# A change to a kernel

A Trainium2 kernel in raw Bass. Each change is traced through the code before it is run; then its result is given, and at the end why.

## The inputs

From the reference program:

~~~python
kernel_name = 'mk_gnn_resnorm_d2_gnn_r32_e14e48'
~~~

The reference program's inputs, by name, type and shape:

~~~text
x: float32 [3125, 64]
src: int32 [100000]
dst: int32 [100000]
edge_attr_3: float32 [100000, 3]
edge_weight1: float32 [100000, 1]
L0_gnn_Wi: float32 [128, 64]
L0_gnn_bi: float32 [128]
L0_gnn_Wq: float32 [4, 128, 128]
L0_gnn_bq: float32 [4, 128]
L0_gnn_Wk: float32 [4, 128, 128]
L0_gnn_bk: float32 [4, 128]
L0_gnn_Wv: float32 [4, 128, 128]
L0_gnn_bv: float32 [4, 128]
L0_gnn_Ws: float32 [4, 128, 128]
L0_gnn_bs: float32 [4, 128]
L0_gnn_Wbeta: float32 [4, 1, 384]
L0_gnn_ln_g: float32 [4, 128]
L0_gnn_ln_b: float32 [4, 128]
L0_gnn_W1: float32 [4, 512, 128]
L0_gnn_b1: float32 [4, 512]
L0_gnn_W2: float32 [4, 128, 512]
L0_gnn_b2: float32 [4, 128]
L0_gnn_Wo: float32 [64, 128]
L0_gnn_bo: float32 [64]
L1_gnn_mw1: float32 [144, 128]
L1_gnn_mb1: float32 [128]
L1_gnn_mw2: float32 [128, 64]
L1_gnn_mb2: float32 [64]
L1_gnn_uw1: float32 [128, 64]
L1_gnn_ub1: float32 [64]
L1_gnn_uw2: float32 [64, 64]
L1_gnn_ub2: float32 [64]
L1_gnn_ln_g: float32 [64]
L1_gnn_ln_b: float32 [64]
~~~

## The kernel

This version passes the check below. Parts that the changes do not touch are left out, as marked.

~~~python
from contextlib import ExitStack
import numpy as np
import concourse.bass as bass
from concourse import mybir
F32 = mybir.dt.float32
BF16 = mybir.dt.bfloat16
I32 = mybir.dt.int32
ALU = mybir.AluOpType
ACT = mybir.ActivationFunctionType
X = mybir.AxisListType.X
P = 128
N = 3125
E = 100000
L = 4
HEADS, DH = 8, 16
HID = HEADS * DH
NB = -(-N // P)
NPAD = NB * P
TILES = -(-E // P) + 2
PLACES = -(-E // P) + NB - 1
CH = 16
RING = 4
CHUNKS = -(-PLACES // CH)
V = CHUNKS * CH
VC = -(-V // P)
FULL, REM = CHUNKS // RING, CHUNKS % RING
G = 4
NG = CH // G
VW = DH + 1
KVW = HID + HEADS * VW
BW = 5
NI = NB // BW
NT = -(-NB // 4)
GW = BW * P
GA = BW * HEADS * VW
HALF = GW // 2
BIG = 1.0e30
START = (RING - 1) * NG + 1
NBASIS = 16
STACK = P // NBASIS
QS, BAND = 2 * HID, KVW
VEC0_W = 3 * HID
VEC1 = {"bo": 0, "mb1": 64, "mb2": 192, "ub1": 256, "ub2": 320, "g": 384, "b": 448}
# ... lines 44 to 50 stand in the diff
        def sb(name, shape, dt=F32):
            return ctx.enter_context(nc.sbuf_tensor(name, shape, dt))
        def sem(name):
            return ctx.enter_context(nc.semaphore(name))
        def sems(name, n):
            return [sem(f"{name}{k}") for k in range(n)]
        bank = [ctx.enter_context(nc.psum_tensor(f"bank{k}", [P, 512], F32)) for k in range(8)]
        kv_table = nc.dram_tensor("kv_table", [NPAD, KVW], F32, kind="Internal").ap()
        src_table = nc.dram_tensor("src_table", [NPAD, HID], F32, kind="Internal").ap()
        flat_dst = nc.dram_tensor("flat_dst", [VC * P * P + P], F32, kind="Internal").ap()
        flat_rst = nc.dram_tensor("flat_rst", [VC * P * P + P], BF16, kind="Internal").ap()
        flat_len = nc.dram_tensor("flat_len", [VC * P * P], F32, kind="Internal").ap()
        flat_rel = nc.dram_tensor("flat_rel", [3, VC * P * P], BF16, kind="Internal").ap()
        flat_blk = nc.dram_tensor("flat_blk", [VC * P], I32, kind="Internal").ap()
        ident = sb("ident", [P, P])
        eps = sb("eps", [P, 1])
        count = bank[4][:, 3 * P:4 * P]
        iota = sb("iota", [P, P])
        place = sb("place", [P, VC])
        centers = sb("centers", [P, 1])
        miss = sb("miss", [P, 1])
        spread = sb("spread", [3 * NG, NG, P], BF16)
        terms = sb("terms", [3 * NG, RING, G * P], BF16)
        ones = sb("ones", [P, NB])
        h = sb("h", [P, NB, HID])
# ... lines 76 to 78 left out
        acc = sb("acc", [P, NB, HEADS * VW])
# ... lines 80 to 84 left out
        resets = sb("resets", [P, 2, CHUNKS, P], BF16)
        rst = resets[:, 0, :, :]
        rst_b = resets[:, 1, :, :]
        rst_sum = sb("rst_sum", [P, CHUNKS, 2])
        cont = sb("cont", [1, CHUNKS])
        w_qs = sb("w_qs", [P, QS])
        w_kv = sb("w_kv", [P, BAND])
        w_1 = sb("w_1", [P, 4 * HID])
        cols = sb("cols", [P, 7])
        b_i = sb("b_i", [P, 1])
        w_2 = sb("w_2", [P, 4, HID])
        vec0 = sb("vec0", [P, VEC0_W])
        vec_qs = sb("vec_qs", [P, QS])
        vec_kv = sb("vec_kv", [P, KVW])
        vec1 = sb("vec1", [P, VEC1_W])
        w_o = sb("w_o", [P, 64])
        m_1 = sb("m_1", [64, 2 * HID])
        u_1 = sb("u_1", [64, 64])
        u_2 = sb("u_2", [64, 64])
        slots = sb("slots", [P, RING, CH, KVW])
        flat_slots = slots[:, :, :, :].rearrange("p a c k -> p (a c k)")
        idx = sb("idx", [P, RING, CH], I32)
        oh = sb("oh", [P, 2, CH, P])
        ohT = sb("ohT", [P, 2, G, P])
        alpha = sb("alpha", [P, HEADS, CH])
        rcol = sb("rcol", [P, 2])
        fwd = sb("fwd", [P, P])
        bwd = sb("bwd", [P, P])
# ... lines 113 to 120 stand in the diff
        shift = sb("shift", [P, HEADS])
        scale = sb("scale", [P, HEADS])
        late = resets[:, :, :, :].rearrange("p a c e -> p (a c e)").bitcast(F32)
        rbf = late[:, 0:2 * CH // STACK * P].rearrange("p (a j e) -> p a j e", a=2, e=P)
        m_1c = late[:, 2 * CH // STACK * P:2 * CH // STACK * P + STACK * HID].rearrange("p (q k) -> p q k", q=STACK)
        at = [0]
        def node_tile(width):
            s = at[0]
            at[0] += width
            assert at[0] <= RING * CH * KVW
            return flat_slots[:, s:s + width]
        def rows_of(n, width=P):
            return node_tile(n * width).rearrange("p (b k) -> p b k", b=n)
        tsrc = rows_of(BW)
        kvst = rows_of(NB, KVW)
        t1, t2, dx = rows_of(BW), rows_of(BW), rows_of(BW)
        g1 = [node_tile(4 * GW).rearrange("p (f k) -> p f k", f=4) for _ in range(2)]
        zT = [node_tile(GW) for _ in range(2)]
        oh_f = oh[:, :, :, :].rearrange("p a c k -> p (a c k)")
        o_c = [oh_f[:, i * GW:(i + 1) * GW].rearrange("p (b k) -> p b k", b=BW) for i in range(NI)]
        spare = oh_f[:, NI * GW:(NI + 1) * GW].rearrange("p (b k) -> p b k", b=BW)
        sq = oh_f[:, 0:BW * 64].rearrange("p (b k) -> p b k", b=BW)
        hidden_last = oh_f[0:64, GW:2 * GW]
        mean_of, var_of, dev_of, inv_of = [[oh_f[:, 2 * GW + (m * 2 * NI + n) * BW:2 * GW + (m * 2 * NI + n + 1) * BW]
                                            for n in range(2 * NI)] for m in range(4)]
# ... lines 146 to 156 left out
        den, rden = [oh_f[:, (NI + 1) * GW + i * BW * HEADS:(NI + 1) * GW + (i + 1) * BW * HEADS].rearrange("p (b h) -> p b h", b=BW)
# ... lines 158 to 174 left out
        rst_r = flat_slots[:, 0:CHUNKS * P // 2].bitcast(BF16).rearrange("p (c e) -> p c e", c=CHUNKS)
# ... lines 176 to 183 left out
        spread_f = flat_slots[0:3 * NG, 12000:12000 + NG * P].rearrange("p (j e) -> p j e", j=NG)
# ... lines 185 to 194 left out
        su_terms, su_termsd, terms_in = sem("su_terms"), sem("su_termsd"), sems("terms_in", RING)
# ... lines 196 to 211 left out
        idx_in = sems("idx_in", RING)
        kv_in = [sems(f"kv_in{k}_", NG) for k in range(RING)]
        slot_free = [sems(f"slot_free{k}_", NG) for k in range(RING)]
# ... lines 215 to 217 left out
        rcol_done, fwd_one, bwd_one = sem("rcol_done"), sem("fwd_one"), sem("bwd_one")
        rows_turned, rows_copied, carry_set = sem("rows_turned"), sem("rows_copied"), sem("carry_set")
        carries_packed = sem("carries_packed")
        f_done, b_done, cols_turned, cols_copied = sem("f_done"), sem("b_done"), sem("cols_turned"), sem("cols_copied")
        gap_done, shift_done, shift_spread, scale_done = sem("gap_done"), sem("shift_done"), sem("shift_spread"), sem("scale_done")
        fwd_two, bwd_two, max_done, arg_done = sem("fwd_two"), sem("bwd_two"), sem("max_done"), sem("arg_done")
        ex_done, ex_turned, w_done = sem("ex_done"), sem("ex_turned"), sem("w_done")
        acc_scaled, acc_done, part_ps = sem("acc_scaled"), sem("acc_done"), sem("part_ps")
# ... lines 226 to 228 left out
        counted = [sums_ready, deviations_ready, x_sums, x_devs, in_ps, in_act, s_ps, q_ev, h_ev, f2_ps, weighed, wo_ps, wo_ev, x_new, x_ps, x_out, src_ps, dst_ps, r_ps, pair_q, pair_s, a_ev, a_ps, acc_done, part_ps, acc_scaled, acc_zero, act_ans, act_req,
                   alpha_done, alpha_turned, arg_done, b_done, bwd_one, bwd_two, carries_packed,
                   carry_set, cols_copied, cols_turned, ex_done, ex_turned, f_done, ffn_act,
                   ffn_ps, fwd_one, fwd_two, gap_done, h_new, composed, composed_kept, flag_ready, flag_ps, flag_out, mean_ready,
# ... lines 233 to 236 left out
                   t_out, t_ps, w_done,
                   *[s for ring in slot_free for s in ring]]
        def turn_of(l, i, k):
            return l * (FULL + (k < REM)) + i
        def after(l, i, k):
            return turn_of(l, i + (k + 1) // RING, (k + 1) % RING)
        def landed(l, i, k, j):
            lost = min(max((j + 1) * G - (PLACES - (CHUNKS - 1) * CH), 0), G) if k == REM - 1 else 0
            short = lost if isinstance(i, int) and i == FULL else 0
            a_pass = G * turn_of(1, 0, k) - lost
            return 16 * a_pass * l + (16 * G * (i + 1) - 16 * short if isinstance(i, int) else 16 * G * i + 16 * G)
# ... lines 248 to 251 left out
        def loaded(c, engine):
            _, values = nc.values_load_multi_w_load_instructions(
# ... lines 254 to 258 left out
        def _(sp):
# ... lines 260 to 285 left out
            for k in range(HEADS):
                for dst, off in ((rst, 0), (rst_r, 1)):
                    sp.dma_start(dst[k * CH:(k + 1) * CH, :, :],
                                 flat_rst[off:off + V * P].rearrange("(c t e) -> t c e", t=CH, e=P)).then_inc(su_tabs, 16)
            def stage_indices(k, l, i):
                c = RING * i + k
                sp.wait_ge(spread_used, START + NG * (l * CHUNKS + c - RING + 1))
                load_indices(k, c)
            def load_indices(k, c):
                sp.dma_start(idx[:, k, :], src_e[:, bass.ds(c * CH, CH)]).then_inc(idx_in[k], 16)
                sp.dma_start(terms[:, k, :], flat_rel[:, bass.ds(c * CH * P, CH * P)].rearrange("f (j x) -> f j x", j=NG))\
# ... lines 297 to 314 left out
            def stage_first(l):
                sp.wait_ge(spread_used, START + NG * CHUNKS * l)
                for k in range(RING):
                    load_indices(k, k)
            def stage_layer(l):
                with sp.Fori(1, FULL) as i:
                    for k in range(RING):
# ... lines 322 to 350 left out
            with sp.Fori(1, FULL) as i:
                for k in range(RING):
# ... lines 353 to 365 left out
        def _(pool):
# ... lines 367 to 373 left out
            uses = [[pool.alloc_register(f"uses{k}_{j}") for j in range(NG)] for k in range(RING)]
            for k in range(RING):
                for j in range(NG):
                    pool.reg_mov(uses[k][j], 0)
            def gather_chunk(k, turn, l, table, width, places=CH):
                used = [pool.snap(uses[k][j]) for j in range(NG)]
                pool.wait_ge(tab_out, 16 * NI * (l + 1))
                pool.wait_ge(idx_in[k], 16 * (turn + 1))
                for j in range(NG):
                    if isinstance(turn, int):
                        pool.wait_ge(slot_free[k][j], START + turn)
                    else:
                        pool.wait_ge(slot_free[k][j], START + used[j])
                        pool.reg_add(uses[k][j], uses[k][j], 1)
                    for t in range(j * G, min((j + 1) * G, places)):
# ... lines 389 to 391 left out
            def gather_rest(l, table, width):
                for k in range(REM):
                    gather_chunk(k, turn_of(l, FULL, k), l, table, width, min(CH, PLACES - (RING * FULL + k) * CH))
            with pool.Fori(0, L) as l:
                with pool.Fori(0, FULL) as i:
                    for k in range(RING):
                        gather_chunk(k, turn_of(l, i, k), l, kv_table, KVW)
                gather_rest(l, kv_table, KVW)
            with pool.Fori(0, FULL) as i:
                for k in range(RING):
                    gather_chunk(k, turn_of(L, i, k), L, src_table, HID)
            gather_rest(L, src_table, HID)
        @block.scalar
        def _(act):
            def turned_onehots(g, j):
                act.wait_ge(sq_spread, START + NG * g + j + 1)
                act.wait_ge(q_spread, START + NG * g + max(j - 1, 0))
                act.activation(ohT[:, j % 2, :, :].rearrange("p a b -> p (a b)"), bank[j % 2][:, :], ACT.Relu,
                               bias=miss[:, 0:1], scale=-1.0).then_inc(ohT_made, 1)
            def onehots(l, g, k, prior):
                act.wait_ge(acc_done, START + CH * (l * CHUNKS + prior))
                for half in range(2):
# ... lines 414 to 417 left out
                    act.wait_ge(oh_far, START + CH * (l * (CHUNKS - 1) + prior) + (half + 1) * CH // 2)
                    act.activation(tiles, tiles, ACT.Relu, bias=1.0, scale=-1.0).then_inc(oh_made, 1)
            def attend_step(l, i, k, ahead):
                g = l * CHUNKS + RING * i + k
                act.wait_ge(rows_turned, START + g + 1)
                act.wait_ge(f_done, START + g)
                act.wait_ge(gap_done, START + g)
                act.copy(f_in[:, :, :, 1:CH + 1], bank[5][0:1, 0:2 * P].rearrange("p (a h t) -> p a h t", a=2, t=CH))\
                    .then_inc(rows_copied, 1)
                act.wait_ge(b_done, START + g)
                act.copy(b_in[:, :, :, 0:CH], bank[5][0:1, 2 * P:4 * P].rearrange("p (a h t) -> p a h t", a=2, t=CH))\
                    .then_inc(rows_copied, 1)
                if ahead:
                    turned_onehots(g + 1, 0)
                act.wait_ge(cols_turned, START + g + 1)
                act.wait_ge(bwd_two, START + g)
                act.copy(icol[:, :], bank[5][:, 0:2]).then_inc(cols_copied, 1)
                if ahead:
                    turned_onehots(g + 1, 1)
                act.wait_ge(shift_spread, START + g + 1)
                act.wait_ge(acc_scaled, START + g)
                act.activation(scale[:, :], bank[5][:, 8:16], ACT.Exp, scale=0.25).then_inc(scale_done, 1)
                act.wait_ge(arg_done, START + g + 1)
                act.wait_ge(ex_turned, START + g)
                act.activation(ex[:, :], bwd[:, :], ACT.Exp, scale=0.25).then_inc(ex_done, 1)
                if ahead:
                    turned_onehots(g + 1, 2)
                    turned_onehots(g + 1, 3)
                    onehots(l, g + 1, k + 1, RING * i + k)
            def load_lengths(c, k):
                act.wait_ge(q_spread, START + NG * (L * CHUNKS + c - 1))
# ... lines 449 to 457 left out
            def message_step(i, k, ahead):
                c = RING * i + k
                g = L * CHUNKS + c
                if ahead:
                    load_lengths(c + 1, k + 1)
                    distances(RING // 2 * i + (k + 1) // 2 + 1, c + 1, k + 1)
                for j in range(NG):
                    silu(g, k, j)
                    if j + 2 < NG:
                        turned_onehots(g, j + 2)
                if ahead:
# ... lines 469 to 471 left out
            def silu(g, k, j):
                act.wait_ge(spread_used, START + NG * g + j + 1)
                s = slots[:, k, j * G:(j + 1) * G, HID:2 * HID]
# ... lines 475 to 520 left out
            def layer(l, last):
                keep_rows(l)
                for j in range(NG):
                    turned_onehots(l * CHUNKS, j)
                with act.Fori(0, FULL) as i:
                    for k in range(RING):
                        attend_step(l, i, k, True)
                for k in range(REM):
                    attend_step(l, FULL, k, k < REM - 1)
# ... lines 530 to 563 left out
            turned_onehots(L * CHUNKS, 0)
            turned_onehots(L * CHUNKS, 1)
            with act.Fori(0, FULL) as i:
                for k in range(RING):
# ... lines 568 to 578 left out
            def deviations_of(*asked):
                for i, m in asked:
                    act.wait_ge(var_ready, START + ASKED.index((i, m)) + 1)
# ... lines 582 to 600 left out
        def _(pe):
            def spread_terms(g, turn, k, j):
                pe.wait_ge(terms_in[k], 16 * (turn + 1))
                pe.wait_ge(ohT_made, START + NG * g + max(j - 1, 0))
                pe.matmul(bank[j % 2][:, :], spread[:, j, :], terms[:, k, :], start=True, stop=True).then_inc(sq_spread, 1)
            def rows(g, k, j, blocks, basis=None):
                pe.wait_ge(ohT_made, START + NG * g + j + 1)
                pe.wait_ge(spread_used, START + NG * g + max(j - 1, 0))
                for t in range(G):
                    o = bank[2 + j % 2][:, t * P:(t + 1) * P]
                    mm = pe.matmul(o, ohT[:, j % 2, t, :], qs[:, blocks[j * G + t], 0:HID],
                                   start=True, stop=basis is None)
                    if basis is not None:
                        q, half = (j * G + t) // (CH // STACK), (j * G + t) % (CH // STACK)
                        mm = pe.matmul(o, rbf[:, k % 2, half, :], m_1c[:, q, :],
                                       start=False, stop=True)
                mm.then_inc(q_spread, 1)
            def add_up(g, k, j, width, done, base):
                pe.wait_ge(done, START + NG * base + j + 1)
                pe.wait_ge(oh_made, START + 2 * g + j // 2 + 1)
                for t in range(j * G, (j + 1) * G):
                    part = next(m for m in range(len(PARTS)) if PARTS[m][0] <= t < PARTS[m][1])
                    first, end = PARTS[part]
                    if t == first:
                        pe.wait_ge(acc_done, START + CH * g + (PARTS[part - 2][1] if part > 1 else PARTS[part - 2][1] - CH))
                    o = (t - first) * HEADS * VW
                    mm = pe.matmul(bank[6 + part % 2][:, o:o + width], oh[:, k % 2, t, :], slots[:, k, t, HID:HID + width],
                                   start=True, stop=True)
                    if t % G == G - 1:
                        mm.then_inc(slot_free[k][j], 1)
                    elif t == end - 1:
                        mm.then_inc(part_ps, 1)
            def block_numbers(c):
                return loaded(c, mybir.EngineType.PE)
            def turn_alpha(g):
                pe.wait_ge(alpha_done, START + NG * g + NG)
# ... lines 637 to 656 stand in the diff
                    .then_inc(cols_turned, 1)
                if ahead:
                    spread_terms(n, turn_n, kn, 1)
                    rows(n, kn, 0, blocks)
                pe.wait_ge(shift_done, START + g + 1)
                pe.wait_ge(cols_copied, START + g + 1)
                pe.wait_ge(oh_made, START + 2 * g + 1)
                pe.matmul(bank[5][:, 8:16], oh[:, k % 2, 0, :], shift[:, :], start=True, stop=True)\
                    .then_inc(shift_spread, 1)
                if ahead:
                    spread_terms(n, turn_n, kn, 2)
                pe.wait_ge(ex_done, START + g + 1)
# ... lines 669 to 684 stand in the diff
                for j in range(NG):
                    rows(g, k, j, blocks, basis)
                    if j + 2 < NG:
                        spread_terms(g, turn, k, j + 2)
            def message_step(i, k, ahead):
                c = RING * i + k
                g = L * CHUNKS + c
                n, kn, turn_n = g + 1, (k + 1) % RING, after(L, i, k)
                if ahead:
                    blocks = block_numbers(c + 1)
                    spread_terms(n, turn_n, kn, 0)
                    spread_terms(n, turn_n, kn, 1)
                add_up(g, k, 0, HID + 1, silu_done, c)
                add_up(g, k, 1, HID + 1, silu_done, c)
                if ahead:
                    pe.wait_ge(rbf_done, START + c + 2)
                    rows(n, kn, 0, blocks, c)
                    spread_terms(n, turn_n, kn, 2)
                    rows(n, kn, 1, blocks, c)
                    spread_terms(n, turn_n, kn, 3)
                for j in (2, 3):
                    add_up(g, k, j, HID + 1, silu_done, c)
                    if ahead:
                        rows(n, kn, j, blocks, c)
# ... lines 709 to 712 left out
            for n, rows_x in enumerate([r_src, r_rel]):
# ... lines 714 to 785 left out
                pe.wait_ge(x_out, START + 2 * i + 2)
                for b in range(BW):
                    mm = pe.matmul(bank[b // 4][:, b % 4 * P:(b % 4 + 1) * P], xT[:, (i * BW + b) * P:(i * BW + b + 1) * P], m_1[:, 0:HID],
                                   start=True, stop=True)
                mm.then_inc(src_ps, 1)
                pe.wait_ge(pair_q, START + 2 * i)
                pe.wait_ge(wo_ev, START + min(i + 2, NI))
                for b in range(BW):
                    mm = pe.matmul(bank[7 if b < 4 else 4][:, b % 4 * P:(b % 4 + 1) * P], xT[:, (i * BW + b) * P:(i * BW + b + 1) * P],
                                   m_1[:, HID:2 * HID], start=True, stop=True)
                mm.then_inc(dst_ps, 1)
            def finish_group(l, i, last):
                if not last:
                    pe.wait_ge(h_new, START + 2 * NI * l + 2 * i + 2)
                    keys(l + 1, i)
                    return
                if i > 0:
                    turn_x(i - 1)
                outputs(i)
                if i > 0:
                    pairs(i - 1)
            def layer(l, last):
                queries(l)
                blocks = block_numbers(0)
# ... lines 810 to 815 stand in the diff
                for k in range(REM):
                    attend_step(l, FULL, k, k < REM - 1)
                pe.wait_ge(ld_layer, 64 * (l + 1))
                turn_rows(l, 0, last)
                expand(l, 0)
                contract(l, 0, lambda: turn_rows(l, 1, last))
                expand(l, 1)
                for i in range(1, NI):
                    finish_group(l, i - 1, last)
                    if i + 1 < NI:
                        contract(l, i, lambda: turn_rows(l, i + 1, last))
                        expand(l, i + 1)
                    else:
                        contract(l, i)
                finish_group(l, NI - 1, last)
                if last:
                    turn_x(NI - 1)
                    pairs(NI - 1)
            LAST = L - 1
            start_rows()
            for i in range(NI):
                pe.wait_ge(in_act, START + 2 * i + 2)
                keys(0, i)
            pe.wait_ge(su_prev, 32)
# ... lines 840 to 842 left out
            blocks = block_numbers(0)
# ... lines 844 to 847 left out
            front(L * CHUNKS, turn_of(L, 0, 0), 0, blocks, 0)
            with pe.Fori(0, FULL) as i:
                for k in range(RING):
# ... lines 851 to 895 left out
        def _(dve):
# ... lines 897 to 909 left out
            dve.memset(f_in[:, :, :, :], -BIG)
            dve.memset(b_in[:, :, :, :], -BIG)
            dve.memset(edge_word[:, :], -5.0)
            step(dve.memset(edge_bf[:, :], -BIG))
# ... lines 914 to 960 left out
                dve.wait_ge(su_turned, k + 1)
                dst = src_e if k < VC else rel_e
                dve.tensor_copy(dst[:, c * P:(c + 1) * P], bank[4 + k % 2][:, 0:P]).then_inc(su_taken, 1)
                dve.wait_ge(su_taken, k + 1)
                dve.tensor_copy(vt[:, 3, 2:3], vt[:, 2, 2:3]).then_inc(su_done, 1)
            step(dve.tensor_scalar(r_near, r_rel, -1.0, float(P), ALU.max, ALU.min))
            step(dve.tensor_copy(r_terms[:, 2, :, :], r_near))
            step(dve.tensor_tensor(r_sq, r_near, r_near, ALU.mult))
            step(dve.tensor_copy(r_terms[:, 0, :, :], r_sq))
            step(dve.tensor_copy(spread[:, :, :], spread_f))
            dve.tensor_tensor(r_terms[:, 1, :, :], r_sq, r_terms[:, 0, :, :], ALU.subtract).then_inc(su_terms, 1)
            dve.wait_ge(su_prev, 32)
            step(dve.tensor_tensor(r_dst, r_dst, r_prev, ALU.not_equal))
            step(dve.tensor_scalar(r_bf[:, :, :], r_dst, -BIG, None, ALU.mult))
            dve.tensor_copy(vt[:, 3, 3:4], vt[:, 2, 3:4]).then_inc(su_rst, 1)
            dve.wait_ge(su_tabs, 16 * 2 * HEADS)
            step(dve.tensor_reduce(rst_sum[:, :, 0], rst[:, :, :], axis=X, op=ALU.add))
            step(dve.tensor_copy(rst_b[:, :, :], rst_r[:, :, ::-1]))
            step(dve.tensor_reduce(rst_sum[:, :, 1], rst_b[:, :, :], axis=X, op=ALU.add))
            step(dve.tensor_scalar(cont[:, :], rst[0:1, :, 0], -1.0, None, ALU.is_ge))
            def onehots(g, k, c, half):
                H = CH // 2
                dve.tensor_tensor(oh[:, k % 2, half * H:(half + 1) * H, :], bc(count[:, :], H),
                                  bcl(rel_e[:, bass.ds(c * CH + half * H, H)], P), ALU.is_equal).then_inc(oh_made, 1)
# ... lines 985 to 994 stand in the diff
            def add_part(g, turn, k, part, blocks, width):
                for t in range(*PARTS[part]):
                    add_place(g, turn, k, t, blocks, width)
            def block_numbers(c):
                return loaded(c, mybir.EngineType.DVE)
            def multiply(g, l, i, k, j):
                dve.wait_ge(kv_in[k][j], landed(l, i, k, j))
                dve.wait_ge(q_spread, START + NG * g + j + 1)
                keys = slots[:, k, j * G:(j + 1) * G, 0:HID]
                dve.tensor_tensor(keys, keys, bank[2 + j % 2][:, :].rearrange("p (t k) -> p t k", t=G),
                                  ALU.mult).then_inc(spread_used, 1)
            def sum_heads(g, k, j):
                dve.wait_ge(spread_used, START + NG * g + j + 1)
# ... lines 1008 to 1030 stand in the diff
                                       f_in[:, 0, :, :].rearrange("p h t -> p (h t)"), -BIG, op0=ALU.add, op1=ALU.max)\
                    .then_inc(f_done, 1)
                dve.wait_ge(rows_copied, START + 2 * g + 2)
                dve.tensor_tensor_scan(b_out[:, :, :].rearrange("p h t -> p (h t)")[:, ::-1],
                                       b_in[:, 1, :, :].rearrange("p h t -> p (h t)")[:, ::-1],
# ... lines 1036 to 1052 stand in the diff
                dve.tensor_tensor_scan(bwd[:, ::-1], Rb, aT[:, ::-1], icol[:, 1:2], op0=ALU.add, op1=ALU.max)\
                    .then_inc(bwd_two, 1)
                dve.wait_ge(fwd_two, START + g + 1)
                dve.wait_ge(bwd_two, START + g + 1)
# ... lines 1057 to 1070 stand in the diff
                    vals = slots[:, k, j * G:(j + 1) * G, HID:KVW].rearrange("p t (h k) -> p t h k", h=HEADS)
                    dve.tensor_tensor(vals, vals, bcl(exs[:, j * G:(j + 1) * G, :], VW), ALU.mult).then_inc(w_done, 1)
                def add(*places):
# ... lines 1074 to 1103 stand in the diff
                dve.tensor_tensor(slots[:, k, j * G:(j + 1) * G, HID:2 * HID], slots[:, k, j * G:(j + 1) * G, 0:HID],
                                  bank[2 + j % 2][:, :].rearrange("p (t k) -> p t k", t=G), ALU.add)\
                    .then_inc(spread_used, 1)
            def message_step(i, k, ahead):
                c = RING * i + k
                turn = turn_of(L, i, k)
                g = L * CHUNKS + c
                n, kn, i_n = g + 1, (k + 1) % RING, i + (k + 1) // RING
                blocks = block_numbers(c)
                add_part(g, turn, k, 0, blocks, HID + 1)
                add_part(g, turn, k, 1, blocks, HID + 1)
                if ahead > 1:
                    dve.wait_ge(slot_free[k][1], START + turn + 1)
                    onehots(n + 1, k, c + 2, 0)
                if ahead:
                    messages(n, i_n, kn, 0)
                    messages(n, i_n, kn, 1)
                add_part(g, turn, k, 2, blocks, HID + 1)
                add_part(g, turn, k, 3, blocks, HID + 1)
                if ahead:
                    messages(n, i_n, kn, 2)
                add_part(g, turn, k, 4, blocks, HID + 1)
                add_part(g, turn, k, 5, blocks, HID + 1)
                if ahead > 1:
                    onehots(n + 1, k, c + 2, 1)
                if ahead:
                    messages(n, i_n, kn, 3)
# ... lines 1131 to 1137 left out
            def begin_layer(l, step):
# ... lines 1139 to 1142 left out
                dve.memset(f_out[:, :, :], -BIG).then_inc(node_done, 1)
                dve.wait_ge(r_ps, START + NT * (l + 1))
                dve.memset(acc[:, :, :], 0.0).then_inc(acc_zero, 1)
                onehots(l * CHUNKS, 0, 0, 0)
                onehots(l * CHUNKS, 0, 0, 1)
# ... lines 1148 to 1159 left out
                for j in range(NG):
                    multiply(l * CHUNKS, l, 0, 0, j)
                    sum_heads(l * CHUNKS, 0, j)
            def group(i):
                return slice(i * BW, (i + 1) * BW)
            def attended(l, i, step):
                sums = acc[:, group(i), :].rearrange("p b (h k) -> p b h k", h=HEADS)
                step(dve.tensor_scalar(den[:, :, :], sums[:, :, :, DH], 1e-16, None, ALU.add))
                step(dve.reciprocal(rden[:, :, :], den[:, :, :]))
                step(dve.tensor_tensor(o_c[i].rearrange("p b (h d) -> p b h d", h=HEADS), sums[:, :, :, 0:DH],
# ... lines 1170 to 1213 left out
                step(dve.tensor_tensor(y, y, xn[:, group(i), :], ALU.add))
                step(dve.tensor_reduce(st[0][:, :], y, axis=X, op=ALU.add))
                step(dve.tensor_scalar(st[0][:, :], st[0][:, :], 1.0 / 64, None, ALU.mult))
                step(dve.tensor_tensor(y, y, bcl(st[0][:, :], 64), ALU.subtract))
                step(dve.tensor_tensor(z, y, y, ALU.mult))
                dve.tensor_reduce(st[1][:, :], z, axis=X, op=ALU.add).then_inc(x_sums, 1)
                dve.wait_ge(x_devs, START + i + 1)
                step(dve.reciprocal(st[0][:, :], x_dev[:, :]))
                dve.tensor_tensor(xn[:, group(i), :], y, bcl(st[0][:, :], 64), ALU.mult).then_inc(x_new, 1)
                dve.wait_ge(x_new, START + i + 1)
            def destinations(i):
                bias = vec1[:, VEC1["mb1"]:VEC1["mb1"] + HID]
                dve.wait_ge(dst_ps, START + i + 1)
                dve.tensor_tensor(qs[:, i * BW:i * BW + 4, 0:HID], bank[7][:, :].rearrange("p (b k) -> p b k", b=4),
                                  bc(bias, 4), ALU.add).then_inc(pair_q, 1)
                dve.tensor_tensor(qs[:, i * BW + 4, 0:HID], bank[4][:, 0:HID], bias, ALU.add).then_inc(pair_q, 1)
            def finish_group(l, i, step, last):
                if not last:
                    projected_keys(l + 1, i)
                    return
                dve.wait_ge(sums_ready, START + NI * l + min(i + 3, NI))
                new_x(i, step)
                if i > 0:
                    destinations(i - 1)
# ... lines 1238 to 1243 stand in the diff
                for k in range(REM):
                    attend_step(l, FULL, k, k < REM - 1)
                dve.wait_ge(acc_done, START + CH * CHUNKS * (l + 1))
                attended(l, 0, step)
                differences(l, 0, step)
                mixed(l, 0, step)
                normed(l, 0, step)
                attended(l, 1, step)
                differences(l, 1, step)
                mixed(l, 1, step)
                attended(l, 2, step)
                attended(l, 3, step)
                normed(l, 1, step)
                for i in range(2, NI):
                    add_feed_forward(l, i - 2)
                    differences(l, i, step)
                    mixed(l, i, step)
                    finish_group(l, i - 2, step, last)
                    normed(l, i, step)
                    if i + 2 == NI - 1:
                        attended(l, NI - 1, step)
                for i in (NI - 2, NI - 1):
                    add_feed_forward(l, i)
                    finish_group(l, i, step, last)
# ... lines 1268 to 1284 left out
            onehots(L * CHUNKS, 0, 0, 0)
            onehots(L * CHUNKS, 0, 0, 1)
            onehots(L * CHUNKS + 1, 1, 1, 0)
            onehots(L * CHUNKS + 1, 1, 1, 1)
            for j in range(NG):
                messages(L * CHUNKS, 0, 0, j)
# ... lines 1291 to 1294 left out
            with dve.Fori(0, FULL) as i:
                for k in range(RING):
# ... lines 1297 to 1299 left out
            dve.wait_ge(acc_done, START + CH * CHUNKS * (L + 1))
# ... lines 1301 to 1319 left out
            def residual(i):
                y, n = y_rows[i], 2 * i
                dve.wait_ge(var_ans, START + ASKED.index((i, 0)) + 1)
# ... lines 1323 to 1328 left out
            def sent(i):
                n = 2 * i + 1
                dve.wait_ge(var_ans, START + ASKED.index((i, 1)) + 1)
# ... lines 1332 to 1350 left out
def lay_out(inp):
# ... lines 1352 to 1362 left out
    wide = lambda v, fill: np.concatenate([v.reshape(*v.shape[:-1], HEADS, DH), np.full((*v.shape[:-1], HEADS, 1), fill, np.float32)],
                                          -1).reshape(*v.shape[:-1], HEADS * VW)
# ... lines 1365 to 1390 left out
    spread = z(3, NG, NG, P)
    for j in range(NG):
        spread[0, j, j], spread[1, j, j], spread[2, j, j] = 1.0, 1.0, -2.0 * n_p
    a["spread"] = spread.reshape(3 * NG, NG, P)
# ... lines 1395 to 1407 left out
~~~

## The check

Each version is built for the chip and then run in the instruction-level simulator with its race detector on. The run must end, and the outputs must be finite and agree with the reference within bounds. A version can fail by a data race, a semaphore race, a deadlock, NaN or inf, wrong values, a read of memory that it has not written, or a refusal by the build. The simulator fills memory that was never written with NaN and refuses most reads of bytes that still belong to an earlier tile. The race detector takes semaphore waits and drains, with what follows from them, as order. Queue order serves between TensorE's matmuls and transposes, except in the row-tile case below; on another engine it does not order a compute instruction's write after an earlier compute instruction's read, whatever the distance. It also counts as data races, when nothing orders them, two engines on one PSUM bank and 32-partition quadrant, reads included; two matmuls from different row tiles of one tiling mode into one bank and quadrant; and two Pool instructions in which different Q7 cores both read or both write the same 16 partitions, the cores being counted from each operand's start partition. A wait on an engine's compute instruction covers its earlier compute instructions. Most reads of SBUF or PSUM bytes last written under another tensor's name are refused, padding included.

## Change 1, to the kernel above

~~~diff
--- before.py
+++ after.py
@@ -44,7 +44,8 @@
 VEC1_W = 512
 FIN_W = P + 64 + NB + 1
 ASKED = ((0, 0), (1, 0), (0, 1), (2, 0), (1, 1), (3, 0), (2, 1), (3, 1), (4, 0), (4, 1))
-PARTS = ((0, 3), (3, 6), (6, 9), (9, 11), (11, 14), (14, 16))
+PARTS = ((0, 3), (3, 6), (6, 9), (9, 12), (12, 14), (14, 16))
+WITHIN = [m for m, (_, end) in enumerate(PARTS) if end % G]
 assert NB % BW == 0 and REM > 1
 def build_program(nc, a, out):
     with ExitStack() as ctx:
@@ -113,8 +114,9 @@
         ex = sb("ex", [P, P])
         f_in = sb("f_in", [1, 2, HEADS, CH + 1])
         b_in = sb("b_in", [1, 2, HEADS, CH + 1])
-        f_out = sb("f_out", [1, HEADS, CH + 1])
-        b_out = sb("b_out", [1, HEADS, CH + 1])
+        fb_out = sb("fb_out", [1, 2 * HEADS * (CH + 1) + 2])
+        f_out, b_out = [fb_out[:, i * HEADS * (CH + 1):(i + 1) * HEADS * (CH + 1)].rearrange("p (h t) -> p h t", h=HEADS) for i in range(2)]
+        c_out = fb_out[:, :].rearrange("p (a x) -> p a x", a=2)[:, :, 0:HEADS * (CH + 1)].rearrange("p a (h t) -> p a h t", h=HEADS)[:, :, :, 0:CH]
         c_row = sb("c_row", [1, 2, P])
         icol = sb("icol", [P, 2])
         gap = sb("gap", [1, HEADS])
@@ -637,20 +639,21 @@
                 pe.wait_ge(w_done, START + NG * g)
                 pe.transpose(bank[4][:, 0:P], alpha[:, :, :].rearrange("p h t -> p (h t)"), ident[:, :])\
                     .then_inc(alpha_turned, 1)
-            def attend_step(l, i, k, ahead):
-                c = RING * i + k
-                g = l * CHUNKS + c
-                n, kn, turn_n = g + 1, (k + 1) % RING, after(l, i, k)
+            def turn_ends(g):
                 pe.wait_ge(fwd_one, START + g + 1)
                 pe.wait_ge(bwd_one, START + g + 1)
                 pe.wait_ge(scale_done, START + g)
                 for m, col in enumerate((fwd[:, P - 1:P], rcol[:, 0:1], bwd[:, 0:1], rcol[:, 1:2])):
                     mm = pe.transpose(bank[5][0:1, m * P:(m + 1) * P], col, ident[:, :])
                 mm.then_inc(rows_turned, 1)
+            def attend_step(l, i, k, ahead):
+                c = RING * i + k
+                g = l * CHUNKS + c
+                n, kn, turn_n = g + 1, (k + 1) % RING, after(l, i, k)
                 if ahead:
                     blocks = block_numbers(c + 1)
                     spread_terms(n, turn_n, kn, 0)
-                pe.wait_ge(carries_packed, START + 2 * g + 2)
+                pe.wait_ge(carries_packed, START + g + 1)
                 pe.wait_ge(rows_copied, START + 2 * g + 2)
                 pe.matmul(bank[5][:, 0:1], c_row[:, 0, :], ones[0:1, 0:1], start=True, stop=True)
                 pe.matmul(bank[5][:, 1:2], c_row[:, 1, :], ones[0:1, 0:1], start=True, stop=True)\
@@ -669,16 +672,18 @@
                 pe.transpose(bank[4][:, P:2 * P], ex[:, :], ident[:, :]).then_inc(ex_turned, 1)
                 if ahead:
                     rows(n, kn, 1, blocks)
+                add_up(g, k, 0, HEADS * VW, w_done, g)
+                if ahead:
                     spread_terms(n, turn_n, kn, 3)
                     rows(n, kn, 2, blocks)
-                add_up(g, k, 0, HEADS * VW, w_done, g)
                 add_up(g, k, 1, HEADS * VW, w_done, g)
                 if ahead:
                     rows(n, kn, 3, blocks)
                 add_up(g, k, 2, HEADS * VW, w_done, g)
+                if ahead:
+                    turn_alpha(n)
+                    turn_ends(n)
                 add_up(g, k, 3, HEADS * VW, w_done, g)
-                if ahead:
-                    turn_alpha(n)
             def front(g, turn, k, blocks, basis=None):
                 spread_terms(g, turn, k, 0)
                 spread_terms(g, turn, k, 1)
@@ -810,6 +815,7 @@
                 pe.wait_ge(h_ev, START + NT * (l + 1))
                 front(l * CHUNKS, turn_of(l, 0, 0), 0, blocks)
                 turn_alpha(l * CHUNKS)
+                turn_ends(l * CHUNKS)
                 with pe.Fori(0, FULL) as i:
                     for k in range(RING):
                         attend_step(l, i, k, True)
@@ -985,10 +991,10 @@
             def add_place(g, turn, k, t, blocks, width):
                 part = next(m for m in range(len(PARTS)) if PARTS[m][0] <= t < PARTS[m][1])
                 first, end = PARTS[part]
-                if t == first and end == CH:
-                    dve.wait_ge(slot_free[k][NG - 1], START + turn + 1)
+                if t == first and end % G == 0:
+                    dve.wait_ge(slot_free[k][end // G - 1], START + turn + 1)
                 elif t == first:
-                    dve.wait_ge(part_ps, START + (len(PARTS) - 1) * g + part + 1)
+                    dve.wait_ge(part_ps, START + len(WITHIN) * g + WITHIN.index(part) + 1)
                 dve.wait_ge(acc_done, START + CH * g + t)
                 a_t, o = acc[:, blocks[t], 0:width], (t - first) * HEADS * VW
                 dve.tensor_tensor(a_t, a_t, bank[6 + part % 2][:, o:o + width], ALU.add).then_inc(acc_done, 1)
@@ -1008,23 +1014,20 @@
                 dve.tensor_reduce(alpha[:, :, j * G:(j + 1) * G].rearrange("p h t -> p t h"),
                                   slots[:, k, j * G:(j + 1) * G, 0:HID].rearrange("p t (h d) -> p t h d", h=HEADS),
                                   axis=X, op=ALU.add).then_inc(alpha_done, 1)
-            def attend_step(l, i, k, ahead):
-                c = RING * i + k
-                turn = turn_of(l, i, k)
-                g = l * CHUNKS + c
-                n, kn, i_n = g + 1, (k + 1) % RING, i + (k + 1) // RING
+            def first_scans(g, c):
                 dve.wait_ge(rows_turned, START + g)
                 dve.tensor_scalar(rcol[:, :], rst_sum[:, c, :], 0.0, None, ALU.add).then_inc(rcol_done, 1)
                 dve.wait_ge(alpha_turned, START + g + 1)
                 aT = bank[4][:, 0:P]
-                R, Rb = rst[:, c, :], rst_b[:, c, :]
-                dve.tensor_tensor_scan(fwd[:, :], R, aT, -BIG, op0=ALU.add, op1=ALU.max).then_inc(fwd_one, 1)
+                dve.tensor_tensor_scan(fwd[:, :], rst[:, c, :], aT, -BIG, op0=ALU.add, op1=ALU.max).then_inc(fwd_one, 1)
                 dve.wait_ge(rcol_done, START + g + 1)
-                dve.tensor_tensor_scan(bwd[:, ::-1], Rb, aT[:, ::-1], -BIG, op0=ALU.add, op1=ALU.max)\
+                dve.tensor_tensor_scan(bwd[:, ::-1], rst_b[:, c, :], aT[:, ::-1], -BIG, op0=ALU.add, op1=ALU.max)\
                     .then_inc(bwd_one, 1)
                 dve.tensor_copy(f_in[:, 0, :, 0:1], f_out[:, :, CH:CH + 1]).then_inc(carry_set, 1)
-                blocks = block_numbers(c)
+            def carries(g, c):
                 dve.wait_ge(carry_set, START + g + 1)
+                dve.wait_ge(cols_turned, START + g)
+                dve.wait_ge(carries_packed, START + g)
                 dve.wait_ge(rows_copied, START + 2 * g + 1)
                 dve.tensor_tensor_scan(f_out[:, :, :].rearrange("p h t -> p (h t)"),
                                        f_in[:, 1, :, :].rearrange("p h t -> p (h t)"),
@@ -1036,17 +1039,21 @@
                                        b_in[:, 0, :, :].rearrange("p h t -> p (h t)")[:, ::-1], -BIG,
                                        op0=ALU.add, op1=ALU.max).then_inc(b_done, 1)
                 dve.wait_ge(f_done, START + g + 1)
-                dve.wait_ge(cols_turned, START + g)
-                dve.tensor_copy(c_row[:, 0, :].rearrange("p (h t) -> p h t", h=HEADS), f_out[:, :, 0:CH])\
-                    .then_inc(carries_packed, 1)
                 dve.wait_ge(b_done, START + g + 1)
+                dve.tensor_copy(c_row[:, :, :].rearrange("p a (h t) -> p a h t", h=HEADS), c_out).then_inc(carries_packed, 1)
                 dve.tensor_tensor(gap[:, :], f_in[:, 0, :, 0], b_out[:, :, 0], ALU.subtract).then_inc(gap_done, 1)
-                dve.tensor_copy(c_row[:, 1, :].rearrange("p (h t) -> p h t", h=HEADS), b_out[:, :, 1:CH + 1])\
-                    .then_inc(carries_packed, 1)
                 dve.wait_ge(gap_done, START + g + 1)
                 dve.wait_ge(shift_spread, START + g)
                 dve.tensor_scalar(shift[0:1, :], gap[:, :], 0.0, cont[:, bass.ds(c, 1)], ALU.min, ALU.mult)\
                     .then_inc(shift_done, 1)
+            def attend_step(l, i, k, ahead):
+                c = RING * i + k
+                turn = turn_of(l, i, k)
+                g = l * CHUNKS + c
+                n, kn, i_n = g + 1, (k + 1) % RING, i + (k + 1) // RING
+                aT = bank[4][:, 0:P]
+                R, Rb = rst[:, c, :], rst_b[:, c, :]
+                blocks = block_numbers(c)
                 dve.wait_ge(cols_copied, START + g + 1)
                 dve.tensor_tensor_scan(fwd[:, :], R, aT, icol[:, 0:1], op0=ALU.add, op1=ALU.max).then_inc(fwd_two, 1)
                 dve.wait_ge(bwd_one, START + g + 1)
@@ -1057,14 +1064,12 @@
                 dve.tensor_tensor(fwd[:, :], fwd[:, :], bwd[:, :], ALU.max).then_inc(max_done, 1)
                 dve.wait_ge(max_done, START + g + 1)
                 dve.tensor_tensor(bwd[:, :], aT, fwd[:, :], ALU.subtract).then_inc(arg_done, 1)
-                if ahead:
-                    multiply(n, l, i_n, kn, 0)
                 dve.wait_ge(scale_done, START + g + 1)
                 dve.wait_ge(acc_done, START + CH * g)
                 a_0 = acc[:, blocks[0], :].rearrange("p (h k) -> p h k", h=HEADS)
                 dve.tensor_tensor(a_0, a_0, bcl(scale[:, :], VW), ALU.mult).then_inc(acc_scaled, 1)
                 if ahead:
-                    sum_heads(n, kn, 0)
+                    multiply(n, l, i_n, kn, 0)
                 dve.wait_ge(ex_turned, START + g + 1)
                 exs = bank[4][:, P:2 * P].rearrange("p (h t) -> p t h", h=HEADS)
                 def weigh(j):
@@ -1074,30 +1079,38 @@
                     for t in places:
                         add_place(g, turn, k, t, blocks, HEADS * VW)
                 weigh(0)
+                if ahead:
+                    sum_heads(n, kn, 0)
                 weigh(1)
-                weigh(2)
+                if ahead:
+                    multiply(n, l, i_n, kn, 1)
                 dve.wait_ge(acc_scaled, START + g + 1)
                 add(0)
+                weigh(2)
+                add(1)
+                if ahead:
+                    sum_heads(n, kn, 1)
+                add(2)
                 weigh(3)
-                add(1)
-                if ahead:
-                    multiply(n, l, i_n, kn, 1)
-                add(2)
-                if ahead:
-                    sum_heads(n, kn, 1)
-                add(3, 4)
+                add(3)
                 if ahead:
                     multiply(n, l, i_n, kn, 2)
-                add(5, 6)
+                add(4)
                 if ahead:
                     sum_heads(n, kn, 2)
+                add(5)
+                if ahead:
+                    multiply(n, l, i_n, kn, 3)
+                add(6)
+                if ahead:
+                    sum_heads(n, kn, 3)
                 add(7, 8)
                 if ahead:
-                    multiply(n, l, i_n, kn, 3)
-                add(9, 10)
-                if ahead:
-                    sum_heads(n, kn, 3)
-                add(11, 12, 13, 14, 15)
+                    first_scans(n, c + 1)
+                add(9, 10, 11)
+                if ahead:
+                    carries(n, c + 1)
+                add(12, 13, 14, 15)
             def messages(g, i, k, j):
                 dve.wait_ge(kv_in[k][j], landed(L, i, k, j))
                 dve.wait_ge(q_spread, START + NG * g + j + 1)
@@ -1238,6 +1251,8 @@
             def layer(l, last):
                 step = Steps(post, START + K_LAYER * l)
                 begin_layer(l, step)
+                first_scans(l * CHUNKS, 0)
+                carries(l * CHUNKS, 0)
                 with dve.Fori(0, FULL) as i:
                     for k in range(RING):
                         attend_step(l, i, k, True)
~~~

### Trace

1. Hunks in order.
 - `PARTS` part 3 becomes (9,12) and part 4 (12,14); `WITHIN` is new.
 - `f_out` and `b_out` become views of one tensor `fb_out`, and `c_out` is an offset view of it.
 - PE: `turn_ends` is split out of `attend_step`; the `carries_packed` wait becomes START+g+1; `add_up` 0 moves earlier; `turn_alpha(n)` and `turn_ends(n)` come before `add_up` 3; the layer start gains `turn_ends`.
 - DVE `add_place`: which semaphore a part waits on.
 - DVE: `first_scans` and `carries` are split out; the two c_row copies become one; both helpers run for n inside step g, between adds.
 - DVE: weigh, multiply, sum_heads and add are reordered; the layer start gains both helpers.

2. Part counts. The ends are 3,6,9,12,14,16, so `WITHIN` = [0,1,2,4]. In PE's `add_up`, t=3,7,11,15 increment `slot_free[k][j]`, and t=2,5,8,13 increment `part_ps`: four per chunk. DVE waits START+4g+1, +2, +3 for parts 0..2 and +4 for part 4. Part 3 waits `slot_free[k][2]` (t=11) and part 5 `slot_free[k][3]` (t=15), both at turn+1. Each of these increments once per chunk, so the values match at g=0 and at later g.

3. Are banks 6/7 reused too soon? PE waits, as `acc_done` offsets from START+16g: part 0 −2 (part 4 of g−1 added), part 1 0, part 2 3, part 3 6, part 4 9, part 5 12. Each is the end of the previous part in that bank. Three places take 3·136=408 ≤ 512 columns. DVE reads a part only after its last matmul, and the next matmul is in the other bank. No conflict.

4. `fb_out` geometry. The width is 2·136+2 = 274, so with a=2 the rows start at 0 and 137. Row 0 gives 17h+t, which is `f_out[h,t]`. Row 1 gives 137+17h+t = 136+17h+(t+1), which is `b_out[h,t+1]`, t=0..15. The last element is 137+119+15=271, the end of `b_out`. This matches the old `b_out[:, :, 1:CH+1]`. The two tail words are never read. The operand has one partition and three free dims, all SBUF fp32. Growth is 8 bytes before padding.

5. Hazards on `f_out`, `b_out` and `c_row`. Could the scan of n overwrite `f_out` while the c_row copy of g still reads it? `dve.wait_ge(carries_packed, START + g)`, called with n, requires the copy of g. The carry copy's read is covered by `carry_set` n+1. `b_out` readers are that copy and gap; `gap_done` g+1 was waited in `carries(g)`. The copy waits `f_done` and `b_done`. `c_row` is read by PE up to `cols_turned`, waited at START+n. PE's `carries_packed` START+g+1 fits one increment per chunk.

6. `f_in`, `gap`, `shift`. `first_scans(n)` writes `f_in[:,0,:,0]`; its readers in g, the f scan and gap, were both waited. ACT writes columns 1..16 after `f_done` and `gap_done`. The `gap` write for n must follow the shift instruction's read in g: PE waits `shift_done` g+1 before `turn_ends(n)`, ACT copies after it, and DVE waits `rows_copied`. `shift` waits `shift_spread` START+n, the read of g.

7. `fwd`, `bwd`, `rcol` in `first_scans(n)`, now inside step g. The last reader of `fwd` is arg (DVE); of `bwd`, ACT's exp; the PE transposes read both earlier. `ex_turned` g+1, waited before weigh, follows `ex_done`, which follows `arg_done`. `rcol` is held by `rows_turned` START+n. The later `fwd_two` waits `cols_copied`, behind PE's transposes.

8. Bank 4. `turn_alpha(n)` waits `w_done` START+4n, so all four exs reads of g are done, and aT's last read by arg is earlier on DVE. A wait on a DVE instruction covers earlier ones. After it PE touches banks 5, 6 and 7 while DVE scans bank 4. The next `ex_turned` write follows `ex_done`, after all aT reads. ACT's one-hot source is in left-out lines; its relation to bank 4 accesses during weigh is not decided by this diff's printed lines.

9. Bank 5. `turn_ends(n)` waits `scale_done` START+n, ACT's last bank 5 read in g; icol was copied earlier. The column matmuls of n wait `rows_copied` 2n+2. At layer start, `turn_ends` runs where the old step began.

10. Does step g deadlock? DVE: multiply 0 needs rows 0, which PE issues after `cols_turned`. Weigh 0 needs `ex_turned`, before `add_up` 0. Multiply 1 needs rows 1, before `add_up` 0. Adds 0..2 need t=2. Add 3 needs t=5: PE first needs weigh 1, and rows 2 needs multiply 0 and ACT's onehot 2, which needs rows 0. Multiply 2 needs rows 2. Multiply 3 needs rows 3, behind t=6, which needs 3 adds, and multiply 1. Add 6 needs t=8. t=9 needs 6 adds, done. All close.

11. Continue. `first_scans(n)` needs `alpha_turned`, behind `add_up` 2 (6 adds) and sum_heads 3, done. PE `turn_ends(n)` needs the scans, and `scale_done` START+n, already met. DVE adds 9..11 need t=11, issued. `carries(n)` needs ACT's two copies: ACT must finish step g, whose one-hots wait `acc_done` 16g and its own chain, then `rows_turned` n+1 and `b_done` START+n. PE t=12 needs 9 adds, t=14 needs 12; both are before `carries`. Adds 12..15 follow. No cycle.

12. Ends of the loops. At layer start PE runs front, `turn_alpha`, `turn_ends`; DVE runs `begin_layer`, `first_scans`, `carries`; ACT then copies. The last REM step has ahead False on both engines, so there is one scan set per chunk. The maximum c+1 is CHUNKS−1. The memset of `f_out` precedes the alpha sums on DVE, so `alpha_turned` covers it before the carry copy.

13. Message phase. DVE adds 0..5, then waits t=7, which needs 3 adds. Parts 2 and 3 need t=8 and t=11, both in `add_up` 2 (t=9 needs 6). Messages 2 needs rows 2, directly after. Part 4 needs t=13 (9 adds), part 5 t=15 (12 adds). `oh` half 1 is rewritten after `slot_free[k][3]`. It closes.

14. Smaller orders. `acc_scaled` g+1 still precedes add 0, and a_0 waits `acc_done` 16g. sum_heads(n) overwrites alpha after `alpha_turned` g+1. `blocks` loads before its first use. Live registers around the c+1 slices are similar to `message_step`, which slices `rel_e` with blocks held.

15. Forecast: no fault is found. The riskiest new access is the scan of n writing `f_out` inside step g, closed by `dve.wait_ge(carries_packed, START + g)`. Residual risk lies in left-out lines and register or space limits. The version should pass.

Verdict before the run: it passes the check (chance of passing: 87 in 100).

### Result

The version passed the check. It also gave the right result on a Trainium2 chip.

## Why change 1 passed

A near version deadlocked:

~~~text
DeadlockException: Deadlock detected!
simulate(): machine quiescent with 7 timeline(s) still parked — deadlock:
  Core 0: PE waits for ACT, ACT waits for DVE, DVE waits for PE.
  The program has branches, so an instruction said to be still to come may never run.
  Core 0: PE is stuck at I-5236 (Matmult, kernel.py:671): ex_done (Sem240) is 14 and must be >= 15. ACT I-1903 (Activation, kernel.py:443) adds 1 on each pass of its loop, and ACT is stuck in that loop at I-2078; 13 more instructions would add to it.
[cut]
~~~

From that version to this one:

~~~diff
--- before.py
+++ after.py
@@ -46,4 +46,5 @@
 ASKED = ((0, 0), (1, 0), (0, 1), (2, 0), (1, 1), (3, 0), (2, 1), (3, 1), (4, 0), (4, 1))
 PARTS = ((0, 3), (3, 6), (6, 9), (9, 12), (12, 14), (14, 16))
+WITHIN = [m for m, (_, end) in enumerate(PARTS) if end % G]
 assert NB % BW == 0 and REM > 1
 def build_program(nc, a, out):
@@ -991,8 +992,8 @@
                 part = next(m for m in range(len(PARTS)) if PARTS[m][0] <= t < PARTS[m][1])
                 first, end = PARTS[part]
-                if t == first and end == CH:
-                    dve.wait_ge(slot_free[k][NG - 1], START + turn + 1)
+                if t == first and end % G == 0:
+                    dve.wait_ge(slot_free[k][end // G - 1], START + turn + 1)
                 elif t == first:
-                    dve.wait_ge(part_ps, START + (len(PARTS) - 1) * g + part + 1)
+                    dve.wait_ge(part_ps, START + len(WITHIN) * g + WITHIN.index(part) + 1)
                 dve.wait_ge(acc_done, START + CH * g + t)
                 a_t, o = acc[:, blocks[t], 0:width], (t - first) * HEADS * VW
~~~

The most breakable place is the pairing of part boundaries with semaphores. With `PARTS` at ends 3, 6, 9, 12, 14, 16, `add_up` tests `t % G == G - 1` first. So t=11 increments `slot_free[k][2]`, and `part_ps` gets only four increments per chunk (t=2, 5, 8, 13). `if t == first and end % G == 0:` sends parts 3 and 5 to `slot_free`. `len(WITHIN) * g + WITHIN.index(part) + 1` makes the others wait for 1, 2, 3, 4 in chunk 0.

The near version sent part 3 to `part_ps` and counted five per chunk. In chunk 0, part 3's wait for START+4 is still met, by t=13. Part 4 then needs START+5, which only chunk 1's t=2 supplies. DVE stays in chunk 0 before add 12.

START is 13, so the message's `ex_done` of 14, needed 15, puts PE in step 1. PE waits for ACT's exponential. ACT likely waits for `arg_done` of step 1, which DVE has not issued. That closes the named ring PE, ACT, DVE; the message does not print the waits of ACT and DVE.

The deciding rule is the code's own `if`/`elif` count.

The trace in hindsight. The forecast was right. Step 2 decided it: four `part_ps` increments per chunk, parts 3 and 5 on `slot_free`. Steps 10, 11 and 13 carry the ring order through both phases and recount correctly.

Step 8 is false where it says "PE touches banks 5, 6 and 7 while DVE scans bank 4". `turn_ends` holds PE at `fwd_one` and `bwd_one` during the first scans; around the second scans PE can also write banks 0, 1 and 2 through `spread_terms` and `rows`. None is bank 4, so its conclusion stands.

Step 8 left ACT's one-hot source open, and step 14's "similar" registers were a guess; the pass settles both for this build and check.

To carry over. When a part boundary moves onto a multiple of the group size, recount which semaphore each last matmul increments, and check that the consumer's choice of semaphore and its per-chunk multiplier follow the same test.
